# A change to a kernel

A Trainium2 kernel in raw Bass. Each change is traced through the code before it is run; then its result is given, and at the end why.

## The inputs

The reference program's inputs, by name, type and shape:

~~~text
L0_attn_x: float32 [16, 256, 128]
L0_attn_W_qkv: float32 [128, 384]
L0_attn_ln_gamma: float32 [8]
L0_attn_ln_beta: float32 [8]
L0_attn_W_proj: float32 [128, 128]
L0_attn_b_proj: float32 [128]
L0_ffn_Win: float32 [128, 64]
L0_ffn_bin_: float32 [64]
L0_ffn_W1: float32 [64, 16]
L0_ffn_b1: float32 [64, 16]
L0_ffn_W2: float32 [64, 16]
L0_ffn_b2: float32 [64]
L0_ffn_Wout: float32 [64, 128]
L0_ffn_bout: float32 [128]
L1_attn_Wq: float32 [128, 128]
L1_attn_bq: float32 [128]
L1_attn_Wk: float32 [128, 128]
L1_attn_bk: float32 [128]
L1_attn_Wv: float32 [128, 128]
L1_attn_bv: float32 [128]
L1_attn_Wo: float32 [128, 128]
L1_attn_bo: float32 [128]
L1_ffn_gamma: float32 [128]
L1_ffn_beta: float32 [128]
L1_ffn_w_q: float32 [2048, 128]
L1_ffn_keys: float32 [8, 32, 2, 128]
L1_ffn_key_in: float32 [1024, 128]
L1_ffn_key_out: float32 [1024, 128]
~~~

## The kernel

This version passes the check below. Parts that the changes do not touch are left out, as marked.

~~~python
import concourse.bass as bass
from concourse import mybir
from contextlib import ExitStack
import numpy as np
P = 128
D = 128
BATCH, SEQ = 16, 256
T = BATCH * SEQ
NT = T // P
HEADS, HD = 16, 8
WIN = 64
GT = 4
NG = NT // GT
GW = GT * P
NP_ = NT // 2
M_FF, INNER = 64, 16
NJ = INNER // 2
TOP_U = SEQ // 5
PH, NK, KD, TOPK = 8, 32, 128, 8
NE = NK * NK
NCH = NE // P
LN_EPS = 1e-5
STAGES = 6
JPE = 3
SLOTS = 64
PAIRS = HEADS // 2
def build(nc, A, out):
    fp32 = mybir.dt.float32
    ALU = mybir.AluOpType
    ACT = mybir.ActivationFunctionType
    X = mybir.AxisListType.X
    ctx = ExitStack()
    with ctx:
        def sb(name, shape):
            return ctx.enter_context(nc.sbuf_tensor(name, shape, fp32))
        def sem(name):
            return ctx.enter_context(nc.semaphore(name))
        def sems(stage, names):
            return {n: sem(f"{stage}_{n}") for n in names.split()}
        x_sb = sb("x_sb", [P, NT, D])
        xT = sb("xT", [P, T])
# ... lines 42 to 80 left out
        bv_bc = sb("bv_bc", [P, D])
        bo_bc = sb("bo_bc", [P, D])
        weff = sb("weff", [P, 2 * PH * NK])
        weffk = sb("weffk", [P, 2 * NK * PH])
        kinT = sb("kinT", [P, NCH, 4, NK])
        kout = sb("kout", [P, NCH, D])
        rowsD = sb("rowsD", [P, 2, 4, NE])
        pg = sb("pg", [P, 1])
        pb_ = sb("pb_", [P, 1])
        work = sb("work", [P, 26000])
# ... lines 91 to 100 left out
        bank = [ctx.enter_context(nc.psum_tensor(f"bank{i}", [P, 512], fp32)) for i in range(8)]
# ... lines 102 to 106 left out
        s_go = sem("s_go")
        s_set = sem("s_set")
# ... lines 109 to 113 left out
        L1 = sems("l1", "hm sq_used pq psq pn nc mr selT str sel rk rm xs S qv k Qn vb vz kT g QM sc mx ex sT sTa sTv pt "
                        "pea pev pv oc bk rec oz on sca oe y cb x")
        pk = sems("pk", "bst bag bve bsd brs bsc xs zt sim m8 cand eq xm c8 fx xp gd nt sr cz ez z rz O E Os W T "
                        "tok o g cg y x dz")
        pk_dm = [sem("pk_dm0"), sem("pk_dm1")]
        last_x = {0: (s_x, 16 * NG)}
        last_x[1] = (ff["x"], 2 + NG)
# ... lines 121 to 164 left out
        OSTEP = 48
# ... lines 166 to 170 left out
        NPAIR = NT // 2
# ... lines 172 to 176 left out
        bna, o = cut(o, 1)
        bnb, o = cut(o, 1)
        o += o % 2
        xs5, o = cut(o, 2 * P)
        zT, o = cut(o, 2 * P)
        top8, o = cut(o, 2, 2 * PH, 8)
        cand, o = cut(o, PH, 20)
        c8, o = cut(o, PH, 8)
        cz, o = cut(o, PH, 8)
        eq1, o = cut(o, 2 * PH)
        guard, o = cut(o, PH)
        negT, o = cut(o, 2, PH)
        zsum, o = cut(o, PH)
        rz, o = cut(o, 2, PH)
        xmask, o = cut(o, NK, PH)
        xrest, o = cut(o, NK, PH)
        rows5, o = cut(o, 2, 4, 512)
        rowsT, o = cut(o, 2, 2, NE)
        G5, o = cut(o, 2, 2 * P, NCH)
        cg, o = cut(o, 2, NE)
        assert o <= 20000, o
        FAR = 1e15
        SPREAD = 60.0
        def keyed(q):
            return bank[1][:, q * 256:(q + 1) * 256].rearrange("p (k h) -> p k h", h=PH)
        def twice(kh):
            return kh.unsqueeze(3).to_broadcast([P, NK, PH, 2])
        def best2(par, q):
            return top8[:, par, q * PH:(q + 1) * PH, 0:2].unsqueeze(1).to_broadcast([P, NK, PH, 2])
        def rowblock(par, b):
            return rows5[:, par, b, :].rearrange("p (k h r) -> p k h r", h=PH, r=2)
        keysn, o = cut(20000, 4, P)
# ... lines 209 to 212 left out
        NWF, NW = 14, 28
        SET_W2O = 3 + JPE
        SET_FFN = SET_W2O + 2
        SET_W1T = SET_FFN + 3
        SET_KEYS = SET_W1T + 1
        SET_ALL = SET_KEYS + 4
        @block.sync
        def _(sp):
            xv = A["L0_attn_x"].rearrange("b (c p) d -> p (b c) d", p=P)
# ... lines 222 to 273 left out
        def _(pool):
# ... lines 275 to 280 left out
                def pair(u, par):
                    pool.wait_ge(s["kT"], u + 1)
                    pool.sem_inc(s_go, 1)
                    for j in range(8):
                        last = nc.gpsimd.tensor_scalar(kM0[:, par, j, :], kR0, gk[:, j:j + 1], bk[:, j:j + 1],
                                                       ALU.mult, ALU.add)
                    last.then_inc(s["kM"], 1)
# ... lines 288 to 290 left out
                    nc.gpsimd.tensor_copy(xs0[:, par, :], xT[:, bass.ds(u * SEQ, SEQ)]).then_inc(s["xs"], 1)
# ... lines 292 to 304 left out
            def values(s):
                nc.gpsimd.tensor_copy(xs1, xT[:, 0:SEQ]).then_inc(s["xs"], 1)
                with pool.Fori(1, NP_) as b:
                    pool.wait_ge(s["qv"], b)
                    nc.gpsimd.tensor_copy(xs1, xT[:, bass.ds(b * SEQ, SEQ)]).then_inc(s["xs"], 1)
            def product_keys(s, f):
                pool.wait_ge(s["bsc"], 2 * f + 2)
                def pair(p):
                    nc.gpsimd.tensor_copy(xs5, xT[:, bass.ds(p * 2 * P, 2 * P)]).then_inc(s["xs"], 1)
                    pool.wait_ge(s["xs"], f * NPAIR + p + 1)
                    pool.sem_inc(s_go, 1)
                    nc.gpsimd.tensor_scalar(zT.rearrange("p (a c t) -> p a t c", a=2, c=4),
                                            xs5.rearrange("p (a t c) -> p a t c", a=2, c=4), bna[:, 0:1], bnb[:, 0:1], ALU.mult, ALU.add).then_inc(s["zt"], 1)
                pair(0)
                with pool.Fori(1, NPAIR) as p:
                    pool.wait_ge(s["o"], 4 * (f * NPAIR + p))
                    pool.wait_ge(s["sim"], 2 * (f * NPAIR + p))
                    pool.sem_inc(s_go, 1)
                    pair(p)
            nc.gpsimd.memset(rowsD[:, :, :, :], 0.0).then_inc(pk["dz"], 1)
            for k in range(STAGES):
                s = pr
                pool.wait_ge(s["tr"], 2 + (k + 1) * NG)
                if k == 0 or k == 2:
                    pool.wait_ge(s_set, SET_FFN)
                    add_row(ffn_add, ff["cb"])
                if k == 1:
                    pool.wait_ge(s_w, 16 * NW)
                    add_row(bproj_bc, L0["cb"])
                    pool.wait_ge(s["ev"], 2 + (k + 1) * NG)
                    head_keys_0(L0)
                if k == 4:
# ... lines 337 to 343 left out
        def _(dve):
# ... lines 345 to 362 left out
            def setup_rest():
# ... lines 364 to 369 left out
                dve.wait_ge(L1["hm"], 1)
                nc.vector.tensor_scalar(gk[:, :], hm8[:, :], gcol[:, 0:1], None, ALU.mult).then_inc(s_set, 1)
                nc.vector.tensor_scalar(bk[:, :], hm8[:, :], bcol[:, 0:1], None, ALU.mult).then_inc(s_set, 1)
                dve.wait_ge(s_ps, 2)
                nc.vector.tensor_copy(w1T[:, :, :].rearrange("p a b -> p (a b)"), bank[1][:, :]).then_inc(s_set, 1)
                nc.vector.tensor_copy(keysT, bank[2][:, :]).then_inc(s_set, 1)
                for half in range(2):
                    nc.vector.tensor_copy(kinT[:, :, :, 16 * half:16 * (half + 1)].rearrange("p j c i -> p i c j"),
                                          bank[3 + half][:, :].rearrange("p (i c j) -> p i c j", c=4, j=NCH)).then_inc(s_set, 1)
                dve.wait_ge(s_ps, 3)
                nc.vector.tensor_copy(weff[:, :], bank[5][:, :]).then_inc(s_set, 1)
                nc.vector.tensor_copy(weffk[:, :].rearrange("p (q k h) -> p q h k", q=2, h=PH),
                                      bank[5][:, :].rearrange("p (q h k) -> p q h k", q=2, k=NK)).then_inc(s_set, 1)
                dve.wait_ge(s_set, SET_ALL)
            def statistics(first, count, s, updated):
                dve.wait_ge(s["x"], updated)
                dve.sem_inc(s_go, 1)
                for t in range(count):
                    nc.vector.bn_stats(stats[:, bass.ds(first + t, 1), :],
                                       x_sb[:, bass.ds(first + t, 1), :]).then_inc(pr["stat"], 1)
            def prep(k):
                s, base = pr, k * NG
# ... lines 392 to 438 left out
                def update(g, par):
                    dve.wait_ge(s["o"], base + g + 3)
                    dve.wait_ge(s["cb"], base + g + 1)
                    xg = x_sb[:, bass.ds(g * GT, GT), :].rearrange("p a b -> p (a b)")
                    nc.vector.scalar_tensor_tensor(xg, bank[4 + par][:, :], 0.5, xg, ALU.mult,
                                                   ALU.add).then_inc(s["x"], 1)
                    statistics(g * GT, GT, s, base + g + 3)
# ... lines 446 to 473 left out
                def scale(u):
                    dve.wait_ge(s["sd"], u + 1)
                    nc.vector.reciprocal(rs0, sd0).then_inc(s["rs"], 1)
                    dve.wait_ge(s["rs"], u + 1)
                    nc.vector.tensor_tensor(qn0.rearrange("p a (h d) -> p (a h) d", d=HD), qc,
                                            rs0.unsqueeze(2).to_broadcast([P, 64, HD]), ALU.mult).then_inc(s["qn"], 1)
# ... lines 480 to 516 left out
                def update(u):
                    dve.wait_ge(s["y"], u + 1)
                    xu = x_sb[:, bass.ds(2 * u, 2), :].rearrange("p a b -> p (a b)")
                    nc.vector.tensor_tensor(xu, bank[6][:, 0:2 * P], xu, ALU.add).then_inc(s["x"], 1)
                    statistics(2 * u, 2, s, u + 1)
# ... lines 522 to 647 left out
                def evacuate(b, i):
                    if not inside(b):
                        return
                    dve.wait_ge(s["pt"], 4 * b + 2 - i)
                    nc.vector.tensor_copy(PT1[:, 2 * i:2 * i + 2, :, :].rearrange("p a b c -> p (a b c)"),
                                          bank[4 + i][:, :]).then_inc(s["pev"], 1)
# ... lines 654 to 667 left out
                def update(b):
                    if not inside(b):
                        return
                    dve.wait_ge(s["y"], b + 1)
                    xu = x_sb[:, bass.ds(2 * b, 2), :].rearrange("p a b -> p (a b)")
                    nc.vector.tensor_tensor(xu, bank[0][:, 0:2 * P], xu, ALU.add).then_inc(s["x"], 1)
                    statistics(2 * b, 2, s, b + 2)
# ... lines 675 to 698 left out
            def product_keys(s, f):
# ... lines 700 to 708 left out
                dve.wait_ge(s["bsd"], f + 1)
                nc.vector.reciprocal(bnrs, bnsd).then_inc(s["brs"], 1)
                dve.wait_ge(s["brs"], 2 * f + 1)
                nc.vector.tensor_tensor(bna, pg[:, :], bnrs, ALU.mult).then_inc(s["bsc"], 1)
                dve.wait_ge(s["bsc"], 2 * f + 1)
                nc.vector.tensor_tensor(bnrs, bnmv[:, 0:1], bna, ALU.mult).then_inc(s["brs"], 1)
                dve.wait_ge(s["brs"], 2 * f + 2)
                nc.vector.tensor_tensor(bnb, pb_[:, :], bnrs, ALU.subtract).then_inc(s["bsc"], 1)
                def front(n, par):
                    dve.wait_ge(s["sim"], base + n + 1)
                    dve.sem_inc(s_go, 1)
                    for c in range(2 * PH):
                        last = nc.vector.max(top8[:, par, c, :], bank[0][:, c * NK:(c + 1) * NK])
                    last.then_inc(s["m8"], 1)
                    dve.wait_ge(s["m8"], base + n + 1)
                    x8, y8 = top8[:, par, 0:PH, :], top8[:, par, PH:2 * PH, :]
                    def rank_sums(at, a, na, b, nb):
                        m = max(na, nb)
                        xa = x8[:, :, a:a + na].to_broadcast([P, PH, m]) if na < m else x8[:, :, a:a + na]
                        yb = y8[:, :, b:b + nb].to_broadcast([P, PH, m]) if nb < m else y8[:, :, b:b + nb]
                        return nc.vector.tensor_tensor(cand[:, :, at:at + m], xa, yb, ALU.add)
                    rank_sums(0, 0, 1, 0, 8)
                    rank_sums(8, 1, 1, 0, 4)
                    rank_sums(12, 2, 6, 0, 1)
                    rank_sums(18, 2, 2, 1, 1).then_inc(s["cand"], 1)
                    nc.vector.tensor_tensor(eq1, top8[:, par, :, 1], top8[:, par, :, 0],
                                            ALU.is_equal).then_inc(s["eq"], 1)
                    nc.vector.tensor_tensor(xmask, keyed(0), x8[:, :, 1].unsqueeze(1).to_broadcast([P, NK, PH]),
                                            ALU.is_ge).then_inc(s["xm"], 1)
                    dve.wait_ge(s["cand"], base + n + 1)
                    dve.sem_inc(s_go, 1)
                    for h in range(PH):
                        last = nc.vector.max(c8[:, h, :], cand[:, h, :])
                    last.then_inc(s["c8"], 1)
                    dve.wait_ge(s["eq"], base + n + 1)
                    dve.wait_ge(s["xm"], base + n + 1)
                    nc.vector.scalar_tensor_tensor(top8[:, par, :, 1], eq1, -FAR, top8[:, par, :, 1], ALU.mult,
                                                   ALU.add).then_inc(s["fx"], 1)
                    nc.vector.scalar_tensor_tensor(xrest, xmask, -FAR, keyed(0), ALU.mult, ALU.add).then_inc(s["xp"], 1)
                    dve.wait_ge(s["c8"], base + n + 1)
                    nc.vector.tensor_scalar(guard, c8[:, :, 0], -1.0, SPREAD, ALU.mult, ALU.add).then_inc(s["gd"], 1)
                    dve.wait_ge(s["fx"], base + n + 1)
                    nc.vector.tensor_tensor(rowblock(par, 2), twice(keyed(1)), best2(par, 0), ALU.add).then_inc(s["sr"], 1)
                    dve.wait_ge(s["gd"], base + n + 1)
                    nc.vector.scalar_tensor_tensor(negT[:, par, :], c8[:, :, 7], -1.0, guard, ALU.mult,
                                                   ALU.min).then_inc(s["nt"], 1)
                    dve.wait_ge(s["xp"], base + n + 1)
                    nc.vector.tensor_tensor(rowblock(par, 1), twice(xrest), best2(par, 1), ALU.add).then_inc(s["sr"], 1)
                    dve.wait_ge(s["nt"], base + n + 1)
                    nc.vector.tensor_tensor(cz, c8, negT[:, par, :].unsqueeze(2).to_broadcast([P, PH, 8]),
                                            ALU.add).then_inc(s["cz"], 1)
                    nc.vector.tensor_tensor(rowblock(par, 0), twice(keyed(0)), best2(par, 0),
                                            ALU.is_equal).then_inc(s["O"], 1)
                    nc.vector.tensor_tensor(rowblock(par, 3), twice(keyed(1)), best2(par, 1),
                                            ALU.is_equal).then_inc(s["O"], 1)
                    dve.wait_ge(s["ez"], base + n + 1)
                    nc.vector.tensor_reduce(zsum, cz, X, ALU.add).then_inc(s["z"], 1)
                    dve.wait_ge(s["z"], base + n + 1)
                    nc.vector.reciprocal(rz[:, par, :], zsum).then_inc(s["rz"], 1)
                def rows(n, par):
                    both = rows5[:, par, 1:3, :].rearrange("p a b -> p (a b)")
                    dve.wait_ge(s["E"], base + n + 1)
                    nc.vector.scalar_tensor_tensor(both, both, 1.0 - 5e-7, both, ALU.is_ge, ALU.mult).then_inc(s["W"], 1)
                    dve.wait_ge(s["W"], base + n + 1)
                    dve.wait_ge(s["Os"], base + n + 1)
                    if not (f == 0 and isinstance(n, int) and n < 2):
                        dve.wait_ge(s["tok"], 2 * (base + n) - 2)
                    for q in (1, 0):
                        nc.vector.transpose(rowsT[:, par, q, :],
                                            rows5[:, par, 2 * q:2 * q + 2, :].rearrange("p b (k e) -> p k b e", e=16)
                                            ).then_inc(s["T"], 1)
                def combine(m, par, gpar):
                    dve.wait_ge(s["g"], 4 * NPAIR * f + 2 * (m - par) + 4)
                    if not (f == 0 and isinstance(m, int) and m < 2):
                        dve.wait_ge(s["y"], base + m - 1)
                    for half in range(2):
                        c = slice(half * 512, (half + 1) * 512)
                        dve.wait_ge(s["tok"], 2 * (base + m) + half + 1)
                        nc.vector.tensor_tensor(cg[:, par, c], bank[2 + half][:, :],
                                                G5[:, gpar, par * P + 64 * half:par * P + 64 * (half + 1), :]
                                                .rearrange("p t j -> p (t j)"),
                                                ALU.mult).then_inc(s["cg"], 1)
                def update(m, par):
                    dve.wait_ge(s["y"], base + m + 1)
                    xm = x_sb[:, bass.ds(m, 1), :].rearrange("p a b -> p (a b)")
                    nc.vector.scalar_tensor_tensor(xm, bank[6 + par][:, 0:D], 0.5, xm, ALU.mult,
                                                   ALU.add).then_inc(s["x"], 1)
                    if f == 0:
                        statistics(m, 1, s, m + 2)
                def tile(i, par, gpar, ahead=True, back=True, done=True):
                    if ahead:
                        front(i + 1, 1 - par)
                    if back:
                        combine(i - 1, 1 - par, gpar)
                    rows(i, par)
                    if done:
                        update(i - 2, par)
                front(0, 0)
                tile(0, 0, 0, back=False, done=False)
                tile(1, 1, 0, done=False)
                with dve.Fori(0, NT // 4 - 1) as i:
                    for c in range(4):
                        tile(4 * i + 2 + c, c % 2, ((c + 1) // 2) % 2)
                tile(NT - 2, 0, 0)
                tile(NT - 1, 1, 1, ahead=False)
                combine(NT - 1, 1, 1)
                update(NT - 2, 0)
                update(NT - 1, 1)
            for k in range(STAGES):
# ... lines 818 to 831 left out
        def _(act):
# ... lines 833 to 863 left out
                def exponentials(u, t):
                    for hh in range(2):
                        act.wait_ge(s["sub"], 4 * u + 2 * t + hh + 5)
                        nc.scalar.activation(E0[:, t, hh, :], E0[:, t, hh, :], ACT.Exp).then_inc(s["ex"], 1)
                def evacuate(u, t):
                    for hh in range(2):
                        act.wait_ge(s["pt"], 4 * u + 2 * t + hh + 1)
                        act.wait_ge(s["pv"], 2 * u + t + 1)
                        at = 8 * t + 4 * hh
                        nc.scalar.activation(PT0[:, at:at + 4, :].rearrange("p a b -> p (a b)"),
                                             bank[5 + hh][:, :], ACT.Copy).then_inc(s["pe"], 1)
                def outputs(u):
                    act.wait_ge(s["ot"], u + 1)
                    nc.scalar.activation(oT0, bank[5][:, 0:2 * P], ACT.Copy).then_inc(s["oe"], 1)
# ... lines 878 to 920 left out
                def exponentials(b, i, order):
                    if not inside(b):
                        return
                    act.wait_ge(s["mx"], 4 * b + order + 1)
                    for g in range(2 * i, 2 * i + 2):
                        last = nc.scalar.activation(E1[:, g, :], bank[i][:, (g % 2) * SEQ:(g % 2 + 1) * SEQ],
                                                    ACT.Exp, bias=mx1[:, g:g + 1])
                    last.then_inc(s["ex"], 1)
# ... lines 929 to 934 left out
                def evacuate(b, i, order):
                    if not inside(b):
                        return
                    act.wait_ge(s["pt"], 4 * b + order + 1)
                    nc.scalar.activation(PT1[:, 2 * i:2 * i + 2, :, :].rearrange("p a b c -> p (a b c)"),
                                         bank[4 + i % 2][:, :], ACT.Copy).then_inc(s["pea"], 1)
# ... lines 941 to 945 left out
                def outputs(b):
                    if not inside(b):
                        return
                    act.wait_ge(s["sca"], b + 1)
                    nc.scalar.activation(oT1.rearrange("p a b -> p (a b)"), bank[7][:, 0:2 * P],
                                         ACT.Copy).then_inc(s["oe"], 1)
# ... lines 952 to 971 left out
            def product_keys(s, f):
                base = f * NT
                act.wait_ge(s["bve"], f + 1)
                nc.scalar.activation(bnsd, bnve, ACT.Sqrt).then_inc(s["bsd"], 1)
                def exponentials(n, par):
                    act.wait_ge(s["cz"], base + n + 1)
                    nc.scalar.activation(cz.rearrange("p h k -> p (h k)"), cz.rearrange("p h k -> p (h k)"),
                                         ACT.Exp).then_inc(s["ez"], 1)
                    act.wait_ge(s["sr"], 2 * (base + n) + 2)
                    act.sem_inc(s_go, 1)
                    both = rows5[:, par, 1:3, :].rearrange("p b (k h r) -> p b k h r", h=PH, r=2)
                    for h in range(PH):
                        last = nc.scalar.activation(both[:, :, :, h, :], both[:, :, :, h, :], ACT.Exp,
                                                    bias=negT[:, par, h:h + 1])
                    last.then_inc(s["E"], 1)
                def scale(n, par):
                    act.wait_ge(s["rz"], base + n + 1)
                    act.sem_inc(s_go, 1)
                    ones = rows5[:, par, 0:4:3, :].rearrange("p b (k h r) -> p b k h r", h=PH, r=2)
                    for h in range(PH):
                        last = nc.scalar.activation(ones[:, :, :, h, :], ones[:, :, :, h, :], ACT.Copy,
                                                    scale=rz[:, par, h:h + 1])
                    last.then_inc(s["Os"], 1)
                def gelu(p, gpar, u):
                    unit = 4 * (f * NPAIR + p) + u
                    act.wait_ge(s["o"], unit + 1)
                    if not (f == 0 and isinstance(p, int) and p < 2):
                        act.wait_ge(s["cg"], 4 * (f * NPAIR + p) - 4)
                    act.sem_inc(s_go, 1)
                    nc.scalar.activation(G5[:, gpar, :, 2 * u:2 * u + 2],
                                         bank[4 + u % 2][:, :].rearrange("p (j t) -> p t j", j=2),
                                         ACT.Gelu).then_inc(s["g"], 1)
                def turn(p, gpar, u, n):
                    gelu(p, gpar, u)
                    gelu(p, gpar, u + 1)
                    exponentials(n, u // 2)
                    scale(n, u // 2)
                for u in range(4):
                    gelu(0, 0, u)
                for n in range(2):
                    exponentials(n, n)
                    scale(n, n)
                with act.Fori(0, NT // 4 - 1) as i:
                    for c in range(4):
                        turn(2 * i + 1 + c // 2, 1 - c // 2, 2 * (c % 2), 4 * i + 2 + c)
                turn(NPAIR - 1, 1, 0, NT - 2)
                turn(NPAIR - 1, 1, 2, NT - 1)
            act.sem_inc(L0["pe"], 2)
            act.sem_inc(pr["ev"], 2)
            for k in range(STAGES):
                prep(k)
                if k == 0:
                    act.wait_ge(s_set, 2)
                if k in (0, 2):
                    ffn(ff, k // 2)
# ... lines 1027 to 1033 left out
        def _(pe):
# ... lines 1035 to 1170 left out
                def outputs(u, last=False):
                    pe.wait_ge(s["oe"], u + 1)
                    pe.wait_ge(s["cb"], NG)
                    pe.wait_ge(s["pe"], 4 * u + 6 if last else 4 * u + 8)
                    for t in range(2):
                        last = nc.tensor.matmul(bank[6][:, t * D:(t + 1) * D], oT0[:, t * P:(t + 1) * P],
                                                wproj[:, :], start=True, stop=True)
                    last.then_inc(s["y"], 1)
# ... lines 1179 to 1399 left out
            def product_keys(s, f):
                base = f * NT
                def similarities(p, par):
                    pe.wait_ge(s["zt"], f * NPAIR + p + 1)
                    if not (f == 0 and isinstance(p, int) and p + par == 0):
                        pe.wait_ge(s["O"], 2 * (base + 2 * p + par))
                    pe.sem_inc(s_go, 1)
                    z = zT[:, par * P:(par + 1) * P]
                    nc.tensor.matmul(bank[0][:, :], z, weff[:, :], start=True, stop=True)
                    nc.tensor.matmul(bank[1][:, :], z, weffk[:, :], start=True, stop=True).then_inc(s["sim"], 1)
                def experts(p, u):
                    unit = 4 * (f * NPAIR + p) + u
                    pe.wait_ge(s["xs"], f * NPAIR + p + 1)
                    if not (f == 0 and isinstance(p, int) and p == 0 and u < 2):
                        pe.wait_ge(s["g"], unit - 1)
                    pe.sem_inc(s_go, 1)
                    for j in range(2):
                        last = nc.tensor.matmul(bank[4 + u % 2][:, j * 2 * P:(j + 1) * 2 * P],
                                                kinT[:, 2 * u + j, :, :].rearrange("p c i -> p (c i)"), xs5,
                                                start=True, stop=True)
                    last.then_inc(s["o"], 1)
                def products(n, par, pair):
                    pe.wait_ge(s["T"], 2 * (base + n) + 2)
                    pe.wait_ge(pk_dm[par], 64 * (f * NPAIR + pair) + 64)
                    xrows = rowsT[:, par, 0, :].rearrange("p (k t) -> p t k", t=32)
                    yrows = rowsD[:, par, :, :].rearrange("p c (k j t) -> p k t c j", k=4, t=32)
                    for half in range(2):
                        if not (f == 0 and isinstance(n, int) and n == 0):
                            pe.wait_ge(s["cg"], 2 * (base + n) - 1 + half)
                        pe.sem_inc(s_go, 1)
                        for t in range(16 * half, 16 * half + 16):
                            for k in range(4):
                                last = nc.tensor.matmul(
                                    bank[2 + half][k * NK:(k + 1) * NK, (t % 16) * NK:(t % 16 + 1) * NK],
                                    xrows[:, t, :], yrows[:, k, t, :, :], start=True, stop=True)
                        last.then_inc(s["tok"], 1)
                def outputs(m, par):
                    if not (f == 0 and isinstance(m, int) and m < 2):
                        pe.wait_ge(s["x"], base + m)
                    pe.wait_ge(s["cg"], 2 * (base + m) + 2)
                    pe.sem_inc(s_go, 1)
                    for j in range(NCH):
                        last = nc.tensor.matmul(bank[6 + par][:, 0:D],
                                                cg[:, par, :].rearrange("p (t j) -> p j t", j=NCH)[:, j, :],
                                                kout[:, j, :], start=(j == 0), stop=(j == NCH - 1))
                    last.then_inc(s["y"], 1)
                def tile(i, par, pair, ahead=None, back=True):
                    if ahead is not None:
                        similarities(ahead, par)
                    if back:
                        outputs(i - 1, 1 - par)
                    if ahead is not None:
                        experts(ahead, 2 * par)
                        experts(ahead, 2 * par + 1)
                    products(i, par, pair)
                pe.wait_ge(s["dz"], 1)
                similarities(0, 0)
                for u in range(4):
                    experts(0, u)
# ... lines 1459 to 1484 left out
_INS = ['L0_attn_x', 'L0_attn_W_qkv', 'L0_attn_ln_gamma', 'L0_attn_ln_beta', 'L0_attn_W_proj', 'L0_attn_b_proj',
# ... lines 1486 to 1499 left out
def kernel(**inputs):
# ... lines 1501 to 1507 left out
    for name, a in named.items():
        arrays[f"in_{name}_dram"] = a
        args[name] = nc.dram_tensor(f"in_{name}_dram", a.shape, _mybir.dt.from_np(a.dtype), kind="ExternalInput").ap()
    out = nc.dram_tensor("out_0_dram", (BATCH, SEQ, D), _mybir.dt.float32, kind="ExternalOutput").ap()
# ... lines 1512 to 1515 left out
~~~

## The check

Each version is built for the chip and then run in the instruction-level simulator with its race detector on. The run must end, and the outputs must be finite and agree with the reference within bounds. A version can fail by a data race, a semaphore race, a deadlock, NaN or inf, wrong values, a read of memory that it has not written, or a refusal by the build. The simulator fills memory that was never written with NaN and refuses most reads of bytes that still belong to an earlier tile.

## Change 1, to the kernel above

~~~diff
--- before.py
+++ after.py
@@ -81,7 +81,6 @@
         bv_bc = sb("bv_bc", [P, D])
         bo_bc = sb("bo_bc", [P, D])
         weff = sb("weff", [P, 2 * PH * NK])
-        weffk = sb("weffk", [P, 2 * NK * PH])
         kinT = sb("kinT", [P, NCH, 4, NK])
         kout = sb("kout", [P, NCH, D])
         rowsD = sb("rowsD", [P, 2, 4, NE])
@@ -114,7 +113,7 @@
         L1 = sems("l1", "hm sq_used pq psq pn nc mr selT str sel rk rm xs S qv k Qn vb vz kT g QM sc mx ex sT sTa sTv pt "
                         "pea pev pv oc bk rec oz on sca oe y cb x")
         pk = sems("pk", "bst bag bve bsd brs bsc xs zt sim m8 cand eq xm c8 fx xp gd nt sr cz ez z rz O E Os W T "
-                        "tok o g cg y x dz")
+                        "tok o g cg y x dz ce tp wm")
         pk_dm = [sem("pk_dm0"), sem("pk_dm1")]
         last_x = {0: (s_x, 16 * NG)}
         last_x[1] = (ff["x"], 2 + NG)
@@ -177,28 +176,31 @@
         bna, o = cut(o, 1)
         bnb, o = cut(o, 1)
         o += o % 2
-        xs5, o = cut(o, 2 * P)
-        zT, o = cut(o, 2 * P)
+        xs5, o = cut(o, P)
+        zT, o = cut(o, 2, P)
         top8, o = cut(o, 2, 2 * PH, 8)
         cand, o = cut(o, PH, 20)
-        c8, o = cut(o, PH, 8)
-        cz, o = cut(o, PH, 8)
-        eq1, o = cut(o, 2 * PH)
+        topP = bank[7][:, 0:128].rearrange("p (c r) -> p c r", r=8)
+        c8 = bank[7][:, 128:192].rearrange("p (h r) -> p h r", r=8)
+        eq1 = bank[7][:, 192:208]
+        xrest = bank[7][:, 256:512].rearrange("p (k h) -> p k h", h=PH)
+        cz, o = cut(o, 2, PH, 8)
         guard, o = cut(o, PH)
         negT, o = cut(o, 2, PH)
         zsum, o = cut(o, PH)
         rz, o = cut(o, 2, PH)
         xmask, o = cut(o, NK, PH)
-        xrest, o = cut(o, NK, PH)
         rows5, o = cut(o, 2, 4, 512)
+        wmask, o = cut(o, 2 * 512)
         rowsT, o = cut(o, 2, 2, NE)
-        G5, o = cut(o, 2, 2 * P, NCH)
+        G5, o = cut(o, 2, 4, NCH, P // 2)
         cg, o = cut(o, 2, NE)
+        csb, o = cut(o, 2, NE)
         assert o <= 20000, o
         FAR = 1e15
         SPREAD = 60.0
-        def keyed(q):
-            return bank[1][:, q * 256:(q + 1) * 256].rearrange("p (k h) -> p k h", h=PH)
+        def keyed(par, q):
+            return bank[par][:, q * 256:(q + 1) * 256].rearrange("p (h k) -> p k h", h=PH)
         def twice(kh):
             return kh.unsqueeze(3).to_broadcast([P, NK, PH, 2])
         def best2(par, q):
@@ -215,7 +217,7 @@
         SET_FFN = SET_W2O + 2
         SET_W1T = SET_FFN + 3
         SET_KEYS = SET_W1T + 1
-        SET_ALL = SET_KEYS + 4
+        SET_ALL = SET_KEYS + 3
         @block.sync
         def _(sp):
             xv = A["L0_attn_x"].rearrange("b (c p) d -> p (b c) d", p=P)
@@ -309,19 +311,56 @@
                     nc.gpsimd.tensor_copy(xs1, xT[:, bass.ds(b * SEQ, SEQ)]).then_inc(s["xs"], 1)
             def product_keys(s, f):
                 pool.wait_ge(s["bsc"], 2 * f + 2)
-                def pair(p):
-                    nc.gpsimd.tensor_copy(xs5, xT[:, bass.ds(p * 2 * P, 2 * P)]).then_inc(s["xs"], 1)
-                    pool.wait_ge(s["xs"], f * NPAIR + p + 1)
+                def normed(n, par):
+                    base = f * NT
+                    if not (f == 0 and isinstance(n, int) and n < 2):
+                        pool.wait_ge(s["sim"], base + n - 1)
+                    nc.gpsimd.tensor_copy(xs5, xT[:, bass.ds(n * P, P)]).then_inc(s["xs"], 1)
+                    pool.wait_ge(s["xs"], base + n + 1)
                     pool.sem_inc(s_go, 1)
-                    nc.gpsimd.tensor_scalar(zT.rearrange("p (a c t) -> p a t c", a=2, c=4),
-                                            xs5.rearrange("p (a t c) -> p a t c", a=2, c=4), bna[:, 0:1], bnb[:, 0:1], ALU.mult, ALU.add).then_inc(s["zt"], 1)
-                pair(0)
-                with pool.Fori(1, NPAIR) as p:
-                    pool.wait_ge(s["o"], 4 * (f * NPAIR + p))
-                    pool.wait_ge(s["sim"], 2 * (f * NPAIR + p))
+                    nc.gpsimd.tensor_scalar(zT[:, par, :].rearrange("p (c t) -> p t c", c=4),
+                                            xs5.rearrange("p (t c) -> p t c", c=4), bna[:, 0:1], bnb[:, 0:1],
+                                            ALU.mult, ALU.add).then_inc(s["zt"], 1)
+                def combine(m, par, gpar):
+                    base = f * NT
+                    pool.wait_ge(s["g"], 4 * NPAIR * f + 2 * (m - par) + 4)
+                    pool.wait_ge(s["ce"], 2 * (base + m) + 2)
+                    if not (f == 0 and isinstance(m, int) and m < 2):
+                        pool.wait_ge(s["y"], base + m - 1)
                     pool.sem_inc(s_go, 1)
-                    pair(p)
+                    for half in range(2):
+                        last = nc.gpsimd.tensor_tensor(
+                            cg[:, par, :].rearrange("p (j t) -> p j t", j=NCH)[:, :, half * 64:half * 64 + 64],
+                            csb[:, par, 512 * half:512 * (half + 1)].rearrange("p (j t) -> p j t", j=NCH),
+                            G5[:, gpar, 2 * par + half, :, :], ALU.mult)
+                    last.then_inc(s["cg"], 1)
+                def threshold(n, par):
+                    base = f * NT
+                    both = rows5[:, par, 1:3, :].rearrange("p a b -> p (a b)")
+                    pool.wait_ge(s["E"], base + n + 1)
+                    pool.sem_inc(s_go, 1)
+                    nc.gpsimd.tensor_scalar(wmask, both, 1.0 - 5e-7, None, ALU.is_ge).then_inc(s["wm"], 1)
+                    pool.wait_ge(s["wm"], base + n + 1)
+                    nc.gpsimd.tensor_tensor(both, both, wmask, ALU.mult).then_inc(s["W"], 1)
+                def tile(n, par, gpar, ahead=True):
+                    threshold(n, par)
+                    if not (isinstance(n, int) and n < 2):
+                        combine(n - 2, par, gpar)
+                    if ahead:
+                        normed(n + 3, 1 - par)
+                for n in range(3):
+                    normed(n, n % 2)
+                for n in range(4):
+                    tile(n, n % 2, 0)
+                with pool.Fori(1, NPAIR // 2 - 1) as q:
+                    for c in range(4):
+                        tile(4 * q + c, c % 2, 1 - c // 2)
+                for n in range(NT - 4, NT):
+                    tile(n, n % 2, 1 - n // 2 % 2, ahead=n + 3 < NT)
+                combine(NT - 2, 0, 1)
+                combine(NT - 1, 1, 1)
             nc.gpsimd.memset(rowsD[:, :, :, :], 0.0).then_inc(pk["dz"], 1)
+            pool.sem_inc(pk["cg"], 2)
             for k in range(STAGES):
                 s = pr
                 pool.wait_ge(s["tr"], 2 + (k + 1) * NG)
@@ -378,8 +417,6 @@
                                           bank[3 + half][:, :].rearrange("p (i c j) -> p i c j", c=4, j=NCH)).then_inc(s_set, 1)
                 dve.wait_ge(s_ps, 3)
                 nc.vector.tensor_copy(weff[:, :], bank[5][:, :]).then_inc(s_set, 1)
-                nc.vector.tensor_copy(weffk[:, :].rearrange("p (q k h) -> p q h k", q=2, h=PH),
-                                      bank[5][:, :].rearrange("p (q h k) -> p q h k", q=2, k=NK)).then_inc(s_set, 1)
                 dve.wait_ge(s_set, SET_ALL)
             def statistics(first, count, s, updated):
                 dve.wait_ge(s["x"], updated)
@@ -718,10 +755,15 @@
                     dve.wait_ge(s["sim"], base + n + 1)
                     dve.sem_inc(s_go, 1)
                     for c in range(2 * PH):
-                        last = nc.vector.max(top8[:, par, c, :], bank[0][:, c * NK:(c + 1) * NK])
+                        last = nc.vector.max(top8[:, par, c, :], bank[par][:, c * NK:(c + 1) * NK])
                     last.then_inc(s["m8"], 1)
                     dve.wait_ge(s["m8"], base + n + 1)
-                    x8, y8 = top8[:, par, 0:PH, :], top8[:, par, PH:2 * PH, :]
+                    nc.vector.tensor_copy(topP, top8[:, par, :, :]).then_inc(s["tp"], 1)
+                    nc.vector.tensor_tensor(xmask, keyed(par, 0),
+                                            top8[:, par, 0:PH, 1].unsqueeze(1).to_broadcast([P, NK, PH]),
+                                            ALU.is_ge).then_inc(s["xm"], 1)
+                    dve.wait_ge(s["tp"], base + n + 1)
+                    x8, y8 = top8[:, par, 0:PH, :], topP[:, PH:2 * PH, :]
                     def rank_sums(at, a, na, b, nb):
                         m = max(na, nb)
                         xa = x8[:, :, a:a + na].to_broadcast([P, PH, m]) if na < m else x8[:, :, a:a + na]
@@ -731,10 +773,8 @@
                     rank_sums(8, 1, 1, 0, 4)
                     rank_sums(12, 2, 6, 0, 1)
                     rank_sums(18, 2, 2, 1, 1).then_inc(s["cand"], 1)
-                    nc.vector.tensor_tensor(eq1, top8[:, par, :, 1], top8[:, par, :, 0],
+                    nc.vector.tensor_tensor(eq1, top8[:, par, :, 1], topP[:, :, 0],
                                             ALU.is_equal).then_inc(s["eq"], 1)
-                    nc.vector.tensor_tensor(xmask, keyed(0), x8[:, :, 1].unsqueeze(1).to_broadcast([P, NK, PH]),
-                                            ALU.is_ge).then_inc(s["xm"], 1)
                     dve.wait_ge(s["cand"], base + n + 1)
                     dve.sem_inc(s_go, 1)
                     for h in range(PH):
@@ -744,31 +784,20 @@
                     dve.wait_ge(s["xm"], base + n + 1)
                     nc.vector.scalar_tensor_tensor(top8[:, par, :, 1], eq1, -FAR, top8[:, par, :, 1], ALU.mult,
                                                    ALU.add).then_inc(s["fx"], 1)
-                    nc.vector.scalar_tensor_tensor(xrest, xmask, -FAR, keyed(0), ALU.mult, ALU.add).then_inc(s["xp"], 1)
+                    nc.vector.scalar_tensor_tensor(xrest, xmask, -FAR, keyed(par, 0), ALU.mult,
+                                                   ALU.add).then_inc(s["xp"], 1)
                     dve.wait_ge(s["c8"], base + n + 1)
                     nc.vector.tensor_scalar(guard, c8[:, :, 0], -1.0, SPREAD, ALU.mult, ALU.add).then_inc(s["gd"], 1)
                     dve.wait_ge(s["fx"], base + n + 1)
-                    nc.vector.tensor_tensor(rowblock(par, 2), twice(keyed(1)), best2(par, 0), ALU.add).then_inc(s["sr"], 1)
+                    nc.vector.tensor_tensor(rowblock(par, 2), twice(keyed(par, 1)), best2(par, 0),
+                                            ALU.add).then_inc(s["sr"], 1)
                     dve.wait_ge(s["gd"], base + n + 1)
                     nc.vector.scalar_tensor_tensor(negT[:, par, :], c8[:, :, 7], -1.0, guard, ALU.mult,
                                                    ALU.min).then_inc(s["nt"], 1)
-                    dve.wait_ge(s["xp"], base + n + 1)
-                    nc.vector.tensor_tensor(rowblock(par, 1), twice(xrest), best2(par, 1), ALU.add).then_inc(s["sr"], 1)
                     dve.wait_ge(s["nt"], base + n + 1)
-                    nc.vector.tensor_tensor(cz, c8, negT[:, par, :].unsqueeze(2).to_broadcast([P, PH, 8]),
+                    nc.vector.tensor_tensor(cz[:, par, :, :], c8, negT[:, par, :].unsqueeze(2).to_broadcast([P, PH, 8]),
                                             ALU.add).then_inc(s["cz"], 1)
-                    nc.vector.tensor_tensor(rowblock(par, 0), twice(keyed(0)), best2(par, 0),
-                                            ALU.is_equal).then_inc(s["O"], 1)
-                    nc.vector.tensor_tensor(rowblock(par, 3), twice(keyed(1)), best2(par, 1),
-                                            ALU.is_equal).then_inc(s["O"], 1)
-                    dve.wait_ge(s["ez"], base + n + 1)
-                    nc.vector.tensor_reduce(zsum, cz, X, ALU.add).then_inc(s["z"], 1)
-                    dve.wait_ge(s["z"], base + n + 1)
-                    nc.vector.reciprocal(rz[:, par, :], zsum).then_inc(s["rz"], 1)
-                def rows(n, par):
-                    both = rows5[:, par, 1:3, :].rearrange("p a b -> p (a b)")
-                    dve.wait_ge(s["E"], base + n + 1)
-                    nc.vector.scalar_tensor_tensor(both, both, 1.0 - 5e-7, both, ALU.is_ge, ALU.mult).then_inc(s["W"], 1)
+                def turn(n, par):
                     dve.wait_ge(s["W"], base + n + 1)
                     dve.wait_ge(s["Os"], base + n + 1)
                     if not (f == 0 and isinstance(n, int) and n < 2):
@@ -777,41 +806,41 @@
                         nc.vector.transpose(rowsT[:, par, q, :],
                                             rows5[:, par, 2 * q:2 * q + 2, :].rearrange("p b (k e) -> p k b e", e=16)
                                             ).then_inc(s["T"], 1)
-                def combine(m, par, gpar):
-                    dve.wait_ge(s["g"], 4 * NPAIR * f + 2 * (m - par) + 4)
-                    if not (f == 0 and isinstance(m, int) and m < 2):
-                        dve.wait_ge(s["y"], base + m - 1)
-                    for half in range(2):
-                        c = slice(half * 512, (half + 1) * 512)
-                        dve.wait_ge(s["tok"], 2 * (base + m) + half + 1)
-                        nc.vector.tensor_tensor(cg[:, par, c], bank[2 + half][:, :],
-                                                G5[:, gpar, par * P + 64 * half:par * P + 64 * (half + 1), :]
-                                                .rearrange("p t j -> p (t j)"),
-                                                ALU.mult).then_inc(s["cg"], 1)
+                def back(n, par):
+                    dve.wait_ge(s["xp"], base + n + 1)
+                    nc.vector.tensor_tensor(rowblock(par, 1), twice(xrest), best2(par, 1), ALU.add).then_inc(s["sr"], 1)
+                    nc.vector.tensor_tensor(rowblock(par, 0), twice(keyed(par, 0)), best2(par, 0),
+                                            ALU.is_equal).then_inc(s["O"], 1)
+                    nc.vector.tensor_tensor(rowblock(par, 3), twice(keyed(par, 1)), best2(par, 1),
+                                            ALU.is_equal).then_inc(s["O"], 1)
+                    dve.wait_ge(s["ez"], base + n + 1)
+                    nc.vector.tensor_reduce(zsum, cz[:, par, :, :], X, ALU.add).then_inc(s["z"], 1)
+                    dve.wait_ge(s["z"], base + n + 1)
+                    nc.vector.reciprocal(rz[:, par, :], zsum).then_inc(s["rz"], 1)
                 def update(m, par):
                     dve.wait_ge(s["y"], base + m + 1)
                     xm = x_sb[:, bass.ds(m, 1), :].rearrange("p a b -> p (a b)")
-                    nc.vector.scalar_tensor_tensor(xm, bank[6 + par][:, 0:D], 0.5, xm, ALU.mult,
+                    nc.vector.scalar_tensor_tensor(xm, bank[6][:, par * D:(par + 1) * D], 0.5, xm, ALU.mult,
                                                    ALU.add).then_inc(s["x"], 1)
                     if f == 0:
                         statistics(m, 1, s, m + 2)
-                def tile(i, par, gpar, ahead=True, back=True, done=True):
+                def tile(i, par, ahead=True, done=True):
                     if ahead:
                         front(i + 1, 1 - par)
-                    if back:
-                        combine(i - 1, 1 - par, gpar)
-                    rows(i, par)
+                    turn(i, par)
+                    if ahead:
+                        back(i + 1, 1 - par)
                     if done:
                         update(i - 2, par)
                 front(0, 0)
-                tile(0, 0, 0, back=False, done=False)
-                tile(1, 1, 0, done=False)
-                with dve.Fori(0, NT // 4 - 1) as i:
-                    for c in range(4):
-                        tile(4 * i + 2 + c, c % 2, ((c + 1) // 2) % 2)
-                tile(NT - 2, 0, 0)
-                tile(NT - 1, 1, 1, ahead=False)
-                combine(NT - 1, 1, 1)
+                back(0, 0)
+                tile(0, 0, done=False)
+                tile(1, 1, done=False)
+                with dve.Fori(1, NPAIR - 1) as p:
+                    tile(2 * p, 0)
+                    tile(2 * p + 1, 1)
+                tile(NT - 2, 0)
+                tile(NT - 1, 1, ahead=False)
                 update(NT - 2, 0)
                 update(NT - 1, 1)
             for k in range(STAGES):
@@ -975,8 +1004,8 @@
                 nc.scalar.activation(bnsd, bnve, ACT.Sqrt).then_inc(s["bsd"], 1)
                 def exponentials(n, par):
                     act.wait_ge(s["cz"], base + n + 1)
-                    nc.scalar.activation(cz.rearrange("p h k -> p (h k)"), cz.rearrange("p h k -> p (h k)"),
-                                         ACT.Exp).then_inc(s["ez"], 1)
+                    flat = cz[:, par, :, :].rearrange("p h k -> p (h k)")
+                    nc.scalar.activation(flat, flat, ACT.Exp).then_inc(s["ez"], 1)
                     act.wait_ge(s["sr"], 2 * (base + n) + 2)
                     act.sem_inc(s_go, 1)
                     both = rows5[:, par, 1:3, :].rearrange("p b (k h r) -> p b k h r", h=PH, r=2)
@@ -996,26 +1025,37 @@
                     unit = 4 * (f * NPAIR + p) + u
                     act.wait_ge(s["o"], unit + 1)
                     if not (f == 0 and isinstance(p, int) and p < 2):
-                        act.wait_ge(s["cg"], 4 * (f * NPAIR + p) - 4)
+                        act.wait_ge(s["cg"], 2 * (f * NPAIR + p))
                     act.sem_inc(s_go, 1)
-                    nc.scalar.activation(G5[:, gpar, :, 2 * u:2 * u + 2],
-                                         bank[4 + u % 2][:, :].rearrange("p (j t) -> p t j", j=2),
+                    nc.scalar.activation(G5[:, gpar, :, 2 * u:2 * u + 2, :].rearrange("p x j t -> p j x t"),
+                                         bank[4 + u % 2][:, :].rearrange("p (j x t) -> p j x t", j=2, x=4),
                                          ACT.Gelu).then_inc(s["g"], 1)
-                def turn(p, gpar, u, n):
-                    gelu(p, gpar, u)
-                    gelu(p, gpar, u + 1)
-                    exponentials(n, u // 2)
-                    scale(n, u // 2)
+                def evacuate(m, par):
+                    act.wait_ge(s["cg"], base + m + 1)
+                    for half in range(2):
+                        act.wait_ge(s["tok"], 2 * (base + m) + half + 1)
+                        act.sem_inc(s_go, 1)
+                        nc.scalar.activation(csb[:, par, 512 * half:512 * (half + 1)], bank[2 + half][:, :],
+                                             ACT.Copy).then_inc(s["ce"], 1)
+                def turn(n, par, p, gpar):
+                    if not (isinstance(n, int) and n < 2):
+                        evacuate(n - 2, par)
+                    exponentials(n, par)
+                    scale(n, par)
+                    if p is not None:
+                        gelu(p, gpar, 2 * (1 - par))
+                        gelu(p, gpar, 2 * (1 - par) + 1)
                 for u in range(4):
                     gelu(0, 0, u)
-                for n in range(2):
-                    exponentials(n, n)
-                    scale(n, n)
+                turn(0, 0, None, 0)
+                turn(1, 1, 1, 1)
+                turn(2, 0, 1, 1)
                 with act.Fori(0, NT // 4 - 1) as i:
                     for c in range(4):
-                        turn(2 * i + 1 + c // 2, 1 - c // 2, 2 * (c % 2), 4 * i + 2 + c)
-                turn(NPAIR - 1, 1, 0, NT - 2)
-                turn(NPAIR - 1, 1, 2, NT - 1)
+                        turn(4 * i + 3 + c, 1 - c % 2, 2 * i + 2 + c // 2, c // 2)
+                turn(NT - 1, 1, None, 0)
+                evacuate(NT - 2, 0)
+                evacuate(NT - 1, 1)
             act.sem_inc(L0["pe"], 2)
             act.sem_inc(pr["ev"], 2)
             for k in range(STAGES):
@@ -1400,22 +1440,21 @@
             def product_keys(s, f):
                 base = f * NT
                 def similarities(p, par):
-                    pe.wait_ge(s["zt"], f * NPAIR + p + 1)
-                    if not (f == 0 and isinstance(p, int) and p + par == 0):
-                        pe.wait_ge(s["O"], 2 * (base + 2 * p + par))
+                    pe.wait_ge(s["zt"], base + 2 * p + par + 1)
+                    if not (f == 0 and isinstance(p, int) and p == 0):
+                        pe.wait_ge(s["O"], 2 * (base + 2 * p + par) - 2)
                     pe.sem_inc(s_go, 1)
-                    z = zT[:, par * P:(par + 1) * P]
-                    nc.tensor.matmul(bank[0][:, :], z, weff[:, :], start=True, stop=True)
-                    nc.tensor.matmul(bank[1][:, :], z, weffk[:, :], start=True, stop=True).then_inc(s["sim"], 1)
+                    nc.tensor.matmul(bank[par][:, :], zT[:, par, :], weff[:, :], start=True,
+                                     stop=True).then_inc(s["sim"], 1)
                 def experts(p, u):
                     unit = 4 * (f * NPAIR + p) + u
-                    pe.wait_ge(s["xs"], f * NPAIR + p + 1)
                     if not (f == 0 and isinstance(p, int) and p == 0 and u < 2):
                         pe.wait_ge(s["g"], unit - 1)
                     pe.sem_inc(s_go, 1)
                     for j in range(2):
                         last = nc.tensor.matmul(bank[4 + u % 2][:, j * 2 * P:(j + 1) * 2 * P],
-                                                kinT[:, 2 * u + j, :, :].rearrange("p c i -> p (c i)"), xs5,
+                                                kinT[:, 2 * u + j, :, :].rearrange("p c i -> p (c i)"),
+                                                xT[:, bass.ds(p * 2 * P, 2 * P)],
                                                 start=True, stop=True)
                     last.then_inc(s["o"], 1)
                 def products(n, par, pair):
@@ -1425,33 +1464,33 @@
                     yrows = rowsD[:, par, :, :].rearrange("p c (k j t) -> p k t c j", k=4, t=32)
                     for half in range(2):
                         if not (f == 0 and isinstance(n, int) and n == 0):
-                            pe.wait_ge(s["cg"], 2 * (base + n) - 1 + half)
+                            pe.wait_ge(s["ce"], 2 * (base + n) - 1 + half)
                         pe.sem_inc(s_go, 1)
                         for t in range(16 * half, 16 * half + 16):
                             for k in range(4):
                                 last = nc.tensor.matmul(
-                                    bank[2 + half][k * NK:(k + 1) * NK, (t % 16) * NK:(t % 16 + 1) * NK],
+                                    bank[2 + half][k * NK:(k + 1) * NK, :]
+                                    .rearrange("p (j t c) -> p t c j", j=NCH, t=16)[:, t % 16, :, :],
                                     xrows[:, t, :], yrows[:, k, t, :, :], start=True, stop=True)
                         last.then_inc(s["tok"], 1)
                 def outputs(m, par):
-                    if not (f == 0 and isinstance(m, int) and m < 2):
-                        pe.wait_ge(s["x"], base + m)
-                    pe.wait_ge(s["cg"], 2 * (base + m) + 2)
+                    pe.wait_ge(s["x"], base + m + 1)
+                    pe.wait_ge(s["cg"], base + m + 3)
                     pe.sem_inc(s_go, 1)
                     for j in range(NCH):
-                        last = nc.tensor.matmul(bank[6 + par][:, 0:D],
-                                                cg[:, par, :].rearrange("p (t j) -> p j t", j=NCH)[:, j, :],
+                        last = nc.tensor.matmul(bank[6][:, par * D:(par + 1) * D],
+                                                cg[:, par, j * P:(j + 1) * P],
                                                 kout[:, j, :], start=(j == 0), stop=(j == NCH - 1))
                     last.then_inc(s["y"], 1)
                 def tile(i, par, pair, ahead=None, back=True):
                     if ahead is not None:
                         similarities(ahead, par)
-                    if back:
-                        outputs(i - 1, 1 - par)
                     if ahead is not None:
                         experts(ahead, 2 * par)
                         experts(ahead, 2 * par + 1)
                     products(i, par, pair)
+                    if back:
+                        outputs(i - 1, 1 - par)
                 pe.wait_ge(s["dz"], 1)
                 similarities(0, 0)
                 for u in range(4):
~~~

### Trace

1. Hunks in order.
- `weffk` goes. `pk` gains `ce`, `tp`, `wm`.
- `xs5` shrinks to P and `zT` becomes [2, P]. `topP`, `c8`, `eq1`, `xrest` move to bank 7. `cz` is doubled, `wmask` and `csb` are new, `G5` is reshaped.
- `keyed` takes a parity. `SET_ALL` drops by one.
- Pool gains `normed`, `combine`, `threshold`, and `cg` is preloaded with 2.
- DVE splits `front`/`turn`/`back` and loses `combine` and the threshold.
- ACT gains `evacuate`, with a new gelu layout and order.
- PE writes one similarity bank per parity, reads `xT` in `experts`, writes (j t c) in `products`, uses one bank 6 for `outputs`, and issues `outputs` after `products`.

2. Setup count. After `SET_KEYS` there remain two `kinT` copies and `weff`, so `SET_KEYS + 3` is the exact number of increments.

3. Space. The new work fields from `xs5` on sum to 128+256+256+160+128+8+16+8+16+256+4096+1024+4096+4096+2048+2048 = 18640 words. The assert allows 20000, so about 1360 must cover what precedes, including the cuts in left-out lines. That offset cannot be formed. No finding.

4. Bank 7 operands. The Trainium skill's PSUM page allows a VectorE instruction one PSUM tensor input.
- Rank sums: `x8` SBUF, `topP` PSUM.
- `eq1`: top8 SBUF, `topP` PSUM.
- `fx`: `eq1` PSUM, top8 SBUF.
- `xp`: `xmask` SBUF, `keyed` PSUM.
- `nt`: `c8` PSUM, `guard` SBUF.
- `cz`: `c8` PSUM, `negT` SBUF.
- Block 1: `xrest` PSUM, `best2` SBUF.

All comply and all writes are fp32. In `product_keys` Pool touches only `rows5`, `wmask`, `csb`, `G5`, `cg`, `xT`, `xs5`, `zT`, `bna` and `bnb`, all SBUF. `topP` is written before its readers, behind `wait_ge(s["tp"], ...)`.

5. Similarity banks. Tile n uses bank n%2. `keyed` reads (h k) as k, h, which matches `weff` and the chunks that `max` reads. PE waits `O >= 2n-2`, which `back(n-2)` reaches with its second is_equal, the last reader of that bank. For n=2 this is 2 after `back(0)`; for f=1, n=0 it is 62, after f=0 tile 30. No conflict remains while `back(n-1)` reads the other bank.

6. `zT` and `xs5`. `normed(2)` waits `sim >= 1`, so tile 0 has been read from `zT[0]`. `normed(n)` sends `xs` to base+n+1 and waits for exactly that, so the read after write is closed. Is the overwrite of `xs5` by `normed(1)` ordered after the `tensor_scalar` of `normed(0)`? No semaphore does it, since `n < 2` skips the wait. Both are Pool instructions over the same partitions, and the GPSIMD page says each core starts N+1 only when it has finished its own share of N. Its warning concerns partitions another core wrote; here each core re-uses only its own. The overwrite is ordered per core, though the detector's view is a residual risk.

7. Expert layout. `experts` writes bank columns j*256+token. The gelu views them as (j x t) with x=4, t=64, and writes `G5[gpar, x, 2u+j, t]`. `products` puts column j*64 + 4t + c in bank 2+half, with rhs order c, j matching the output's c, j (4 by 8). `combine` reads csb as (j t), takes `G5[gpar, 2*par+half]`, and writes cg at j*128 + half*64 + token. `outputs` takes `cg[j*P:(j+1)*P]`. Token order is natural, as with the former 4t+c. Values agree.

8. `xT` read directly on PE. The `xs` wait is gone. The earlier `similarities(0, 0)` waits on `zt`, whose producer read `xs5` filled from `xT` on Pool; Pool's stage waits in the k=4 branch are left out. For the later rewrite, ACT consumes every expert unit through `o` before leaving the stage.

9. Loop coverage.
- Pool: tiles 0-3, then q=1..6 gives 4..27, then 28..31. `normed` covers 0..2, then 3..31. Tile 4 combines m=2, pair 1, gpar 1; tile 6 combines m=4, pair 2, gpar 0; tile 30 combines m=28, pair 14, gpar 0. The tail takes pair 15 at gpar 1.
- ACT: turns 0, 1, 2, then 3..30, then 31. Turn 3 does pair 2 u=0,1 at gpar 0; turn 30 does pair 15 u=2,3 at gpar 1. `evacuate` covers 0..31.
- DVE: tiles 0, 1, then 2..29, 30, 31.

10. `cg` counts. With 2 preloaded, `combine(m)` yields base+m+3.
- `outputs(m)` waits that value.
- `evacuate(m)` waits base+m+1, so `combine(m-2)` has freed `csb[par]`.
- The gelu of pair p waits 2p, i.e. `combine(2p-3)`, the last reader of that G5 half. For f=1, p=0 it waits 32, after pair 14 of f=0, which used gpar 0.
- `combine(m)` waits `y >= m-1`, freeing `cg[par]`.
- `products` waits `ce` 2n-1 and 2n, matching each evacuated half; for f=1, n=0 that is 63 and 64.

11. Bank 6. Is the other half still being read when `outputs(m)` starts? Update 0's `statistics` needs x=2 after one update, so one increment precedes it. `x >= base+m+1` therefore means `update(m-1)` finished. The bank-wide clearing by `start=True` then touches no open group.

12. Deadlock, middle tile i. The PE calls are left out; the two-similarities-ahead reading follows from `similarities(ahead, par)`.
- PE `outputs(i-1)` needs Pool `combine(i-1)` in Pool tile i+1, behind `threshold(i+1)`.
- That needs E(i+1), hence DVE `back(i+1)` in DVE tile i, before `update(i-2)`. `front(i+1)` needs sim(i+1), issued in PE tile i-1.
- DVE `turn(i)` needs W(i), from Pool `threshold(i)` after E(i), and Os(i), from ACT turn i.
- ACT turn i+1 starts with `evacuate(i-1)`, needing products(i-1) and `combine(i-3)`.
- `update(i-2)` needs `outputs(i-2)`, in PE tile i-1, which needs `combine(i-2)` in Pool tile i, ahead of `threshold(i+1)`.
- PE experts in tile i need gelu units up to 2i+3, made in ACT turn i. For odd i those need `combine(i-2)`, reachable after E(i), which precedes them in the same turn.
- Pool `normed(i+3)` needs sim(i+1), already issued.

No cycle. At the end, `outputs(31)` waits for `update(30)`, which waits only for `outputs(30)`, and `evacuate(30)` follows turn 31 freely.

13. `ez` at the start. `back(0)` issues both `sr` and then waits `ez`; ACT needs only `cz(0)` for it, after gelus on experts that do not need DVE. It advances.

14. `wmask` and rows5. `threshold(n)` starts after E(n), whose `sr` came after DVE waited W(n-1), so `wmask` is free. `wm` orders mask to product, and `turn` waits both W and Os before the transposes.

15. Weighing. No certain fault was found. The riskiest new access is `xs5` being overwritten by the next `normed`, closed by per-core Pool order rather than a semaphore; next is the shared bank 6, closed by `pe.wait_ge(s["x"], base + m + 1)`. The unseen start offset of the work area and the unseen PE calls leave some doubt. The forecast is a pass, with a race report as the main alternative.

Verdict before the run: it passes the check (chance of passing: 79 in 100).

### Result

The version failed with a data race.

~~~text
RaceCondition: Single-core race (core 0)
WRITE(work) without proper synchronization with prior op READ(work) which is Pool instruction #184, but this WRITE is only synchronized with Pool instructions through #183.
Prior Instruction I-591 :  PL TensorScalarPtr out=[dt.float32@work_set+184:[[26000, 128], [1, 32], [32, 4]]] in=[dt.float32@work_set+56:[[26000, 128], [1, 128]], dt.float32@work_set+53:[[26000, 128], [1, 1]], dt.float32@work_set+54:[[26000, 128], [1, 1]]] op0=AluOpType.mult reverse0=False op1=AluOpType.add reverse1=False apply_transpose=False is_tensor_scalar_addr=False is_scalar_tensor_tensor=False is_tensor_tensor_scan=False negate_second_output=False  update:S[pk_zt]++1
Current Instruction I-592 :  PL TensorCopy out=[dt.float32@work_set+56:[[26000, 128], [1, 128]]] in=[dt.float32@xT_set+128:[[4096, 128], [1, 128]]]  update:S[pk_xs]++1
~~~

## Trying a fix

Pool instruction #184 (I-591) is the `tensor_scalar` of `normed(0, 0)`: it reads `xs5` at work_set+56, with `bna` and `bnb` at +53 and +54, and writes `zT` at +184. I-592 is the `tensor_copy` of `normed(1, 1)`, from xT_set+128, overwriting `xs5`. The last Pool wait, on `xs`, covers only the copy before #184, hence "through #183". Later calls wait `sim >= base + n - 1`, which proves tile n-2 was read from `zT`, not that tile n-1 finished reading `xs5`. The change dropped the old loop's two waits, of which `sim` covered that read. Step 6 saw the gap and trusted program order. The repair must wait for `zt >= base + n` before the copy. The waits on `E` already protect `wmask`.

~~~diff
--- before.py
+++ after.py
@@ -316,4 +316,6 @@
                     if not (f == 0 and isinstance(n, int) and n < 2):
                         pool.wait_ge(s["sim"], base + n - 1)
+                    if not (f == 0 and isinstance(n, int) and n == 0):
+                        pool.wait_ge(s["zt"], base + n)
                     nc.gpsimd.tensor_copy(xs5, xT[:, bass.ds(n * P, P)]).then_inc(s["xs"], 1)
                     pool.wait_ge(s["xs"], base + n + 1)
~~~

Each `normed` raises `zt` once, so base + n is exactly the count after the previous call, in both stages and inside the Pool loop. The increment belongs to an earlier Pool instruction, so the wait cannot deadlock, and no space is added. The other reused buffers have waits on recount. What remains is a second fault the early stop hid, in the left-out sync DMA code, the PE calls or the new work offsets. Chance of passing: 76 in 100.

The patched version passed the check.

The run confirms that the `zt` wait closes the reported race and that the check finds no second fault; it was not run on a chip. The patch cures the fault and keeps the whole change. It gives up only the overlap of a refill with the previous `tensor_scalar`.

From `normed(3)` on in each pass, the `wm` wait in `threshold` already covered the earlier read, so the new wait is redundant there.

## Why change 1 failed

The deciding rule comes from the message: Pool issue order does not count as synchronisation, so a wait or an explicit drain must cover the last read. Before the change, `pool.wait_ge(s["sim"], 2 * (f * NPAIR + p))` waited for the whole previous pair, and PE had waited for its `zt`.

On a chip, by the GPSIMD page a core starts the next instruction after finishing its share. Both operands start at partition 0 over 128 partitions, so the same core reads and rewrites each word. Only the checker objects; not run on a chip.

The trace in hindsight. Step 6 went wrong. It noted "No semaphore does it, since `n < 2` skips the wait", and then closed the question with "The overwrite is ordered per core". That argument concerns the silicon; the check runs a race detector. It was left as "a residual risk".

The printed code gave a hint: `normed` waits on `xs` between two Pool instructions over the same partitions, and `threshold` waits on `wm` in the same way. Step 6 also missed the count at `normed(2)`: `sim >= 1` covers `zt` of tile 0, one tile short of the last reader. With `f == 1`, `normed(1)` and `normed(2)` lag in the same way. The patched version waits at all of these.

Step 13 says that `back(0)` issues both `sr`. It issues only the second, and `front(0)` issues the first; both still come before the wait on `ez`, so the conclusion stands. Step 14 holds: `E(n)` needs the second `sr`, which DVE issues in `back(n)` after `turn(n-1)` waited for `W`. Step 15 ranked this access first, yet the forecast followed the wrong rule.

To carry over. When a Pool instruction overwrites a buffer, check for each refill, the first trips included, that some wait, or for a reader on Pool an explicit drain, ahead of it covers the last instruction that read the buffer, directly or through a chain of waits, even when the reader is also on Pool. A count that lags one tile does not cover it, and the detector does not accept Pool issue order.
